# A change to a kernel

A Trainium2 kernel in raw Bass. Each change is traced through the code before it is run; then its result is given, and at the end why.

## The inputs

From the reference program:

~~~python
kernel_name = 'mk_lm_tower_d1_tok_ids768_r4_317f6e'
~~~

The reference program's inputs, by name, type and shape:

~~~text
x: int32 [16, 128]
mask_BS_i1_0: int32 [16, 128]
L0_tok_tok_table: float32 [30522, 192]
L0_tok_seg_table: float32 [2, 192]
L0_tok_pos_table: float32 [128, 192]
L0_tok_gamma: float32 [192]
L0_tok_beta: float32 [192]
L0_attn_qA: float32 [192, 48]
L0_attn_qB: float32 [48, 192]
L0_attn_kA: float32 [192, 48]
L0_attn_kB: float32 [48, 192]
L0_attn_vA: float32 [192, 48]
L0_attn_vB: float32 [48, 192]
L0_attn_o_w: float32 [192, 192]
L0_ffn_w_fc: float32 [768, 192]
L0_ffn_b_fc: float32 [768]
L0_ffn_w_proj: float32 [192, 768]
L0_ffn_b_proj: float32 [192]
L0_ffn_alpha_e: float32 [3]
L0_ffn_alpha_r: float32 [3]
~~~

## The kernel

This version passes the check below. Parts that the changes do not touch are left out, as marked.

~~~python
import concourse.bass as bass
from concourse import mybir
from contextlib import ExitStack
B, T, D = 16, 128, 192
HEADS, HD = 6, 32
# ... lines 6 to 11 stand in the diff
GROUP = 4
NG = B // GROUP
GT = GROUP * T
HC = HID // 128
EPS = 1e-5
MASKED = -1e30
SCALE = float(HD) ** -0.5
EMBEDS, RATIOS = (96, 144, 192), (2, 3, 4)
NC9 = len(EMBEDS) * len(RATIOS)
# ... lines 21 to 32 stand in the diff
        def sb(name, shape, dt=fp32):
            return ctx.enter_context(nc.sbuf_tensor(name, shape, dt))
        def sem(name):
            return ctx.enter_context(nc.semaphore(name))
        ids_sb = sb("ids_sb", [T, B], mybir.dt.int32)
        seg_i = sb("seg_i", [T, B], mybir.dt.int32)
        seg_f = sb("seg_f", [T, B])
        seg_rows = sb("seg_rows", [T, 2 * D])
        seg_diff = sb("seg_diff", [T, D])
# ... lines 42 to 63 stand in the diff
        ident = sb("ident", [128, 128])
        ident_b = sb("ident_b", [128, 128], bf16)
        causal = sb("causal", [128, T], bf16)
        half_neg = sb("half_neg", [T, 1])
        eps_sb = sb("eps_sb", [T, 1])
        H = sb("H", [T, B * D])
        seg_add = sb("seg_add", [T, D])
        emb_sum = sb("emb_sum", [T, D])
        bn = [sb(f"bn{k}", [T, 6]) for k in range(3)]
        mv = [sb(f"mv{k}", [T, 2]) for k in range(3)]
# ... lines 74 to 80 stand in the diff
        qkT = sb("qkT", [KH, 4 * T])
        vaug = sb("vaug", [T, B * HEADS * VW])
        smax = sb("smax", [T, HEADS])
        nmax = sb("nmax", [T, HEADS])
        p = sb("p", [T, HEADS * T])
        pT = sb("pT", [T, HEADS * T])
        rsum = sb("rsum", [T, HEADS])
# ... lines 88 to 95 stand in the diff
        ps_s = pb("ps_s", HPB)
        s_bank = [ps_s[:, j * PB:(j + 1) * PB] for j in range(HPB)]
        s_all = ps_s[:, :].rearrange("p (j n) -> p j n", j=HPB)[:, :, 0:2 * T]
        ps_w = [ps_qk, ps_v, *s_bank, ps_pv]
        ps_c = [ps_ow, ps_x]
        ps_h = [ps_x, *s_bank[:2]]
        ps_y = [ps_qk, ps_v, ps_pv, ps_ow]
        ids_in = sem("ids_in")
        emb_in = sem("emb_in")
        attn_in = sem("attn_in")
        rope_in = sem("rope_in")
        ffn_in = sem("ffn_in")
        tok_in = [sem(f"tok_in{b}") for b in range(B)]
        tok_rows = sem("tok_rows")
        pool_c = sem("pool_c")
# ... lines 111 to 117 stand in the diff
        emb_done = sem("emb_done")
        stats = [sem(f"stats{k}") for k in range(3)]
        rstd_done = [sem(f"rstd_done{k}") for k in range(3)]
        ve_done = [sem(f"ve_done{k}") for k in range(3)]
        bn_done = [sem(f"bn_done{k}") for k in range(3)]
        seg_added = sem("seg_added")
        emb_summed = sem("emb_summed")
        scaled = sem("scaled")
        h1_done = sem("h1_done")
        rope_parts = sem("rope_parts")
        smax_done = sem("smax_done")
# ... lines 129 to 134 stand in the diff
        qk_ps = sem("qk_ps")
        v_ps = sem("v_ps")
        v_done = sem("v_done")
        qk_done = sem("qk_done")
        qkT_ps = sem("qkT_ps")
        qkT_done = sem("qkT_done")
        s_ps = sem("s_ps")
        max_done = sem("max_done")
        p_done = sem("p_done")
        pT_ps = sem("pT_ps")
        pT_done = sem("pT_done")
        pv_ps = sem("pv_ps")
        o_done = sem("o_done")
# ... lines 148 to 160 stand in the diff
        def row(t, b):
            return t[:, bass.ts(b, D)]
        def pipeline(eng, step, after=None):
            for t in range(FIRST, STEADY[0]):
                step(t)
                if after:
                    after(t)
            with eng.Fori(STEADY[0], STEADY[1]) as t:
# ... lines 169 to 174 stand in the diff
            eng.wait_ge(sem, count)
        def is_row(t, d):
# ... lines 177 to 182 stand in the diff
            sp.dma_start(seg_i[:, :], seg).then_inc(emb_in, 16)
            sp.dma_start(seg_rows[:, :], seg_table.partition_broadcast(T)).then_inc(emb_in, 16)
            sp.dma_start(pos_sb[:, :], pos_table).then_inc(emb_in, 16)
            sp.dma_start(gamma_sb[:, :], gamma.partition_broadcast(T)).then_inc(emb_in, 16)
# ... lines 187 to 201 stand in the diff
            def gather(b):
                pool.indirect_dma_start(out=row(H, b), out_offset=None, in_=tok_table,
                                        in_offset=bass.IndirectOffsetOnAxis(ap=ids_sb[:, b:b + 1], axis=0))\
                    .then_inc(tok_in[b], 16)
            for b in range(AHEAD):
                gather(b)
# ... lines 208 to 214 stand in the diff
            pool.wait_ge(pool_c, 7)
            for m in (ident, ident_b):
                pool.affine_select(out=m[:, :], in_=m[:, :], compare_op=ALU.not_equal, fill=1.0, base=0,
# ... lines 218 to 224 stand in the diff
                pool.wait_ge(ve_done[k], b + 1)
# ... lines 226 to 258 stand in the diff
                pool.tensor_tensor(rows, rows, b1[:, :].unsqueeze(1).to_broadcast([T, GROUP, D]), ALU.add)\
                    .then_inc(res_done, 1)
        @block.scalar
        def _(act):
            act.dma_start(projA[:, :], qkvA).then_inc(attn_in, 16)
# ... lines 264 to 285 stand in the diff
                    act.copy(vaug[:, bass.ts(b, HEADS * VW)].rearrange("p (h e) -> p h e", e=VW)[:, :, 0:HD],
                             ps_v[:, 0:D].rearrange("p (h e) -> p h e", e=HD)).then_inc(v_done, 1)
                if is_row(t, LAG_S):
                    b = t - LAG_S
                    act.wait_ge(max_done, b + 1)
                    if later(t, LAG_S):
                        act.wait_ge(pT_ps, b)
                    for h in range(HEADS):
                        e = act.activation(p[:, h * T:(h + 1) * T],
                                           s_bank[h // 2][:, (h % 2) * T:(h % 2 + 1) * T],
                                           ACT.Exp, bias=nmax[:, h:h + 1], scale=SCALE)
                    e.then_inc(p_done, 1)
                if is_row(t, -LEAD_LN1):
                    b = t + LEAD_LN1
# ... lines 300 to 306 stand in the diff
                    if later(t):
                        act.wait_ge(s_ps, b)
                    act.copy(qkT[:, :], ps_qk[0:KH, 0:4 * T]).then_inc(qkT_done, 1)
                if is_row(t, LAG_S):
                    b = t - LAG_S
                    act.wait_ge(pT_ps, b + 1)
                    if later(t, LAG_S):
                        act.wait_ge(pv_ps, b)
                    act.copy(pT[:, :].rearrange("p (j n) -> p j n", j=HPB), s_all).then_inc(pT_done, 1)
                if is_row(t, LAG_PV):
                    b = t - LAG_PV
                    act.wait_ge(oT_ps, b + 1)
                    if later(t, LAG_PV):
                        act.wait_ge(ow_ps, b)
                    act.copy(oT[:, :], ps_pv[0:KH, 0:2 * T]).then_inc(oT_done, 1)
# ... lines 322 to 338 stand in the diff
        @block.vector
        def _(dve):
            dve.wait_ge(emb_in, 5 * 16)
            dve.tensor_copy(seg_f[:, :], seg_i[:, :]).then_inc(seg_done, 1)
# ... lines 343 to 349 stand in the diff
                dve.bn_aggr(mv[k][:, :], bn[k][:, :]).then_inc(stats[k], 1)
            def normalize(k, b, dst, x, done):
# ... lines 352 to 377 stand in the diff
                    sp3 = sin_part[:, :].rearrange("p (h e) -> p h e", e=HD)
                    half = HD // 2
                    dve.wait_ge(qk_ps, b + 1)
                    if later(t, 0):
                        dve.wait_ge(qk_done, b)
                    dve.tensor_tensor(cos_part[:, :].rearrange("p (h e) -> p h e", e=HD), q3,
                                      cos_sb[:, :].unsqueeze(1).to_broadcast([T, 2 * HEADS, HD]), ALU.mult)\
                       .then_inc(rope_parts, 1)
                    dve.tensor_tensor(sp3[:, :, 0:half], q3[:, :, half:HD],
                                      sin_sb[:, 0:half].unsqueeze(1).to_broadcast([T, 2 * HEADS, half]),
                                      ALU.mult).then_inc(rope_parts, 1)
                    dve.tensor_tensor(sp3[:, :, half:HD], q3[:, :, 0:half],
                                      sin_sb[:, half:HD].unsqueeze(1).to_broadcast([T, 2 * HEADS, half]),
                                      ALU.mult).then_inc(rope_parts, 1)
                    dve.wait_ge(rope_parts, 3 * b + 3)
                    if later(t, 0):
                        dve.wait_ge(qkT_ps, b)
                    dve.tensor_tensor(qk[:, :], cos_part[:, :], sin_part[:, :], ALU.add).then_inc(qk_done, 1)
                if is_row(t, LAG_S):
                    b = t - LAG_S
# ... lines 398 to 402 left out
                    if later(t, LAG_S):
                        dve.wait_ge(p_done, b)
                    dve.tensor_scalar(nmax[:, :], smax[:, :], -SCALE, None, ALU.mult).then_inc(max_done, 1)
                if is_row(t, LAG_PV):
                    b = t - LAG_PV
                    pv3 = ps_pv[:, 0:HEADS * VW].rearrange("p (h e) -> p h e", e=VW)
                    dve.wait_ge(pv_ps, b + 1)
                    dve.reciprocal(rsum[:, :].unsqueeze(2), pv3[:, :, HD:VW]).then_inc(rsum_done, 1)
                    dve.wait_ge(rsum_done, b + 1)
                    if later(t, LAG_PV):
                        dve.wait_ge(oT_ps, b)
                    dve.tensor_tensor(o[:, :].rearrange("p (h e) -> p h e", e=HD), pv3[:, :, 0:HD],
                                      rsum[:, :].unsqueeze(2).to_broadcast([T, HEADS, HD]), ALU.mult)\
                       .then_inc(o_done, 1)
                if is_row(t, LAG_OW):
                    b = t - LAG_OW
                    dve.wait_ge(ow_ps, b + 1)
# ... lines 420 to 486 stand in the diff
                    if later(t, LAG_S):
                        pe.wait_ge(pT_done, b)
                    for c in range(2):
                        for j in range(HPB):
                            pe.matmul(s_bank[j][:, c * T:(c + 1) * T], ident_b[:, :], causal[:, :],
                                      start=True, stop=False)
                        for j in range(HPB):
                            part = slice(j * HD, (j + 1) * HD)
                            mm = pe.matmul(s_bank[j][:, c * T:(c + 1) * T], qkT[part, c * T:(c + 1) * T],
                                           qkT[part, (2 + c) * T:(3 + c) * T], start=False,
                                           stop=True)
                    mm.then_inc(s_ps, 1)
                if is_row(t, LAG_OW):
                    b = t - LAG_OW
                    pe.wait_ge(oT_done, b + 1)
                    if later(t, LAG_X2):
                        pe.wait_ge(x2T_done, b - 1)
                    elif later(t, LAG_OW):
                        pe.wait_ge(h1_done, b)
                    for c in range(2):
                        mm = pe.matmul(ps_ow[:, 0:D], oT[:, c * T:(c + 1) * T], wo_sb[:, c * D:(c + 1) * D],
                                       start=(c == 0), stop=(c == 1))
                    mm.then_inc(ow_ps, 1)
                if is_row(t, LAG_PV):
# ... lines 511 to 513 left out
                    if later(t, LAG_PV):
                        pe.wait_ge(oT_done, b)
                    for h in range(HEADS):
                        s = 2 * (h % HPB) + h // HPB
                        mm = pe.matmul(ps_pv[:, h * VW:(h + 1) * VW], pT[:, s * T:(s + 1) * T],
                                       vaug[:, bass.ds(b * (HEADS * VW) + h * VW, VW)], start=True, stop=True,
                                       skip_group_check=True)
                    mm.then_inc(pv_ps, 1)
                if is_row(t, 0):
                    b = t
                    pe.wait_ge(qk_done, b + 1)
                    for c in range(4):
                        mm = pe.transpose(ps_qk[0:KH, c * T:(c + 1) * T], qk[:, c * KH:(c + 1) * KH], ident[:, :])
                    mm.then_inc(qkT_ps, 1)
                if is_row(t, -LEAD_LN1):
                    b = t + LEAD_LN1
# ... lines 530 to 537 stand in the diff
                    pe.wait_ge(o_done, b + 1)
                    for c in range(2):
                        mm = pe.transpose(ps_pv[0:KH, c * T:(c + 1) * T], o[:, c * KH:(c + 1) * KH], ident[:, :])
                    mm.then_inc(oT_ps, 1)
                if is_row(t, LAG_X2):
                    b = t - LAG_X2
                    pe.wait_ge(x2_done, b + 1)
                    if not isinstance(b, int) or b + 1 < B:
# ... lines 546 to 553 stand in the diff
                    pe.wait_ge(p_done, b + 1)
                    for h in range(HEADS):
                        mm = pe.transpose(s_bank[h // 2][:, (h % 2) * T:(h % 2 + 1) * T],
                                          p[:, h * T:(h + 1) * T], ident[:, :])
                    mm.then_inc(pT_ps, 1)
            def coefficients(t):
                for n in COEF_STEPS.get(t, ()):
                    pe.wait_ge(mix_done, 2)
# ... lines 562 to 608 stand in the diff
    from concourse.bass_utils import run_bass_kernel_spmd
    a = {k: np.asarray(v) for k, v in inputs.items()}
    t = lambda k: a[k].T
    f = np.float32
    inv = f(1.0) / np.power(f(10000.0), np.arange(0, HD, 2, dtype=f) / f(HD))
    angle = np.outer(np.arange(T, dtype=f), inv).astype(f)
    cos, sin = np.cos(angle).astype(f), np.sin(angle).astype(f)
    arrays = {
        "ids": t("x"),
        "seg": t("mask_BS_i1_0"),
        "tok_table": a["L0_tok_tok_table"],
        "seg_table": a["L0_tok_seg_table"].reshape(-1),
# ... lines 621 to 636 stand in the diff
    }
    arrays = {k: np.ascontiguousarray(v) for k, v in arrays.items()}
    nc = bacc.Bacc("TRN2", target_bir_lowering=False, num_devices=1)
    args = [nc.dram_tensor(f"in_{k}", v.shape, mybir.dt.from_np(v.dtype), kind="ExternalInput").ap()
            for k, v in arrays.items()]
    out = nc.dram_tensor("out_0", (B, T, D), mybir.dt.float32, kind="ExternalOutput").ap()
# ... lines 643 to 645 left out
~~~

## The check

Each version is built for the chip and then run in the instruction-level simulator with its race detector on. The run must end, and the outputs must be finite and agree with the reference within bounds. A version can fail by a data race, a semaphore race, a deadlock, NaN or inf, wrong values, a read of memory that it has not written, or a refusal by the build. The simulator fills memory that was never written with NaN and refuses most reads of bytes that still belong to an earlier tile.

## Change 1, to the kernel above

~~~diff
--- before.py
+++ after.py
@@ -6,6 +6,8 @@
 RANK = 48
 HID = 768
 KH = D // 2
+KC = 2 * D // 128
+PARTS = [(k, 128, "hi") for k in range(KC)] + [(0, 128, "lo"), (1, D - 128, "lo")]
 HPB = HEADS // 2
 PB = 512
 VW = HD + 1
@@ -21,12 +23,18 @@
 LAG_S, LAG_PV, LAG_OW, LAG_X2 = 1, 2, 3, 4
 LEAD_EMB, LEAD_ST0, LEAD_LN0, LEAD_LN1 = 4, 3, 2, 1
 FIRST, LAST = -LEAD_EMB, B - 1 + LAG_X2
-COEF_STEPS = {0: range(0, 3), 1: range(3, 7), 2: range(7, 4 + HC + 1)}
-AHEAD = 3
+N0 = 2 * KC
+NCOEF = N0 + HC + 1
+COEF_STEPS = {0: range(0, 4), 1: range(4, 8), 2: range(8, NCOEF)}
+AHEAD = 4
+EARLY = 0
+SPLIT_STEPS = {B - LEAD_EMB: range(0, 4), B - LEAD_EMB + 1: range(4, N0 + 2),
+               B - LEAD_EMB + 2: range(N0 + 2, N0 + 4), B - LEAD_EMB + 3: range(N0 + 4, N0 + HC)}
 STEADY = (LAG_X2 + 1, B - LEAD_EMB)
+HID_STEP = B + LAG_S
 def lm_layer(nc, ids, seg, tok_table, seg_table, pos_table, gamma, beta, qkvA, qkvB, o_w,
              w_fc, b_fc, w_proj, b_proj, alpha_e, alpha_r, m_in, m_out, rope_cos, rope_sin, out):
-    fp32, bf16 = mybir.dt.float32, mybir.dt.bfloat16
+    fp32, bf16, f32r = mybir.dt.float32, mybir.dt.bfloat16, mybir.dt.float32r
     ALU, ACT, AX = mybir.AluOpType, mybir.ActivationFunctionType, mybir.AxisListType
     ctx = ExitStack()
     with ctx:
@@ -42,22 +50,22 @@
         pos_sb = sb("pos_sb", [T, D])
         gamma_sb = sb("gamma_sb", [T, D])
         beta_sb = sb("beta_sb", [T, D])
-        projA = sb("projA", [RANK, 3 * D])
+        projA = sb("projA", [RANK, 3 * 2 * D])
         projB = sb("projB", [RANK, 3 * D])
-        wqkv = sb("wqkv", [KH, 2 * 3 * D])
+        wqkv = {"hi": sb("wqkv_hi", [128, KC * 3 * D], f32r), "lo": sb("wqkv_lo", [128, 2 * 3 * D], f32r)}
         wo_sb = sb("wo_sb", [KH, 2 * D])
-        fc_raw = sb("fc_raw", [KH, 2 * HID])
-        w0 = sb("w0", [KH, 2 * HID])
-        proj_raw = sb("proj_raw", [128, HC * D])
+        w0 = sb("w0", [128, KC * HID])
+        w0_part = {"hi": sb("w0_hi", [128, KC * HID], f32r), "lo": sb("w0_lo", [128, 2 * HID], f32r)}
         w1 = sb("w1", [128, HC * D])
+        w1_parts = sb("w1_parts", [128, HC * 2 * D], f32r)
         bfc_sb = sb("bfc_sb", [128, HC])
         b0 = sb("b0", [128, HC])
         bproj_sb = sb("bproj_sb", [T, D])
         b1 = sb("b1", [T, D])
         alphas = sb("alphas", [NC9, 2])
-        m_in_sb = sb("m_in_sb", [NC9, D])
+        m_in_sb = sb("m_in_sb", [NC9, 2 * D])
         m_out_sb = sb("m_out_sb", [NC9, HID])
-        mix = sb("mix", [NC9, D + 1])
+        mix = sb("mix", [NC9, 2 * D + 1])
         ones9 = sb("ones9", [NC9, T])
         cos_sb = sb("cos_sb", [T, HD])
         sin_sb = sb("sin_sb", [T, HD])
@@ -74,7 +82,8 @@
         ve = [sb(f"ve{k}", [T, 1]) for k in range(3)]
         rstd = [sb(f"rstd{k}", [T, 1]) for k in range(3)]
         x1 = sb("x1", [T, D])
-        x1T = sb("x1T", [KH, 2 * T])
+        x1_parts = sb("x1_parts", [T, 2 * D])
+        x1T = sb("x1T", [128, KC * T], f32r)
         cos_part = sb("cos_part", [T, 2 * D])
         sin_part = sb("sin_part", [T, 2 * D])
         qk = sb("qk", [T, 2 * D])
@@ -88,8 +97,10 @@
         o = sb("o", [T, D])
         oT = sb("oT", [KH, 2 * T])
         x2 = sb("x2", [T, D])
-        x2T = sb("x2T", [KH, 2 * B * T])
-        hT = sb("hT", [128, HC * GT])
+        x2_parts = sb("x2_parts", [T, 2 * D])
+        x2T = sb("x2T", [128, KC * B * T], f32r)
+        h_act = [sb(f"h_act{k}", [128, GT]) for k in range(2)]
+        hT = {"hi": sb("hT_hi", [128, HC * GT], f32r), "lo": sb("hT_lo", [128, HC * GT], f32r)}
         def pb(name, banks=1):
             return ctx.enter_context(nc.psum_tensor(name, [128, banks * PB], fp32))
         ps_qk, ps_v, ps_pv, ps_ow, ps_x = (pb(f"ps_{n}")[:, :] for n in ("qk", "v", "pv", "ow", "x"))
@@ -111,7 +122,10 @@
         consts_done = sem("consts_done")
         seg_done = sem("seg_done")
         wqkv_ps = sem("wqkv_ps")
-        wqkv_done = sem("wqkv_done")
+        wqkv_hi = sem("wqkv_hi")
+        wqkv_lo = sem("wqkv_lo")
+        w_hi = sem("w_hi")
+        w_lo = sem("w_lo")
         mix_done = sem("mix_done")
         coef_ps = sem("coef_ps")
         coef_used = sem("coef_used")
@@ -129,6 +143,8 @@
         rsum_done = sem("rsum_done")
         norm0_done = sem("norm0_done")
         h0_done = sem("h0_done")
+        x1_norm = sem("x1_norm")
+        x1_hi = sem("x1_hi")
         x1_done = sem("x1_done")
         x1T_ps = sem("x1T_ps")
         x1T_done = sem("x1T_done")
@@ -148,13 +164,19 @@
         oT_ps = sem("oT_ps")
         oT_done = sem("oT_done")
         ow_ps = sem("ow_ps")
+        x2_norm = sem("x2_norm")
+        x2_hi = sem("x2_hi")
         x2_done = sem("x2_done")
         x2T_ps = sem("x2T_ps")
         x2T_done = sem("x2T_done")
         res_done = sem("res_done")
         h_ps = sem("h_ps")
         h_done = sem("h_done")
+        h_hi = sem("h_hi")
+        h_split = sem("h_split")
         h_used = sem("h_used")
+        row_ps = sem("row_ps")
+        half_added = sem("half_added")
         y_done = sem("y_done")
         stored = sem("stored")
         block = ctx.enter_context(nc.Block())
@@ -169,6 +191,8 @@
                 step(t)
             for t in range(STEADY[1], LAST + 1):
                 step(t)
+                if after:
+                    after(t)
         def wait_apart(eng, sem, count):
             if not isinstance(count, int):
                 eng.wait_ge(sem, 1)
@@ -177,6 +201,25 @@
             return not isinstance(t, int) or 0 <= t - d < B
         def later(t, d=0):
             return not isinstance(t, int) or t - d >= 1
+        def early(t):
+            return isinstance(t, int) and t < EARLY
+        def embed(eng, b):
+            eng.tensor_tensor(seg_add[:, :], seg_diff[:, :],
+                              seg_f[:, bass.ds(b, 1)].to_broadcast([T, D]), ALU.mult).then_inc(seg_added, 1)
+            wait_apart(eng, seg_added, b + 1)
+            eng.tensor_tensor(emb_sum[:, :], seg_add[:, :], pos_sb[:, :], ALU.add).then_inc(emb_summed, 1)
+            wait_apart(eng, emb_summed, b + 1)
+            eng.wait_ge(tok_rows, b + 1)
+            eng.tensor_tensor(row(H, b), row(H, b), emb_sum[:, :], ALU.add).then_inc(emb_done, 1)
+        def scale_shift(eng, b):
+            wait_apart(eng, norm0_done, b + 1)
+            eng.tensor_tensor(row(H, b), row(H, b), gamma_sb[:, :], ALU.mult).then_inc(scaled, 1)
+            wait_apart(eng, scaled, b + 1)
+            eng.tensor_tensor(row(H, b), row(H, b), beta_sb[:, :], ALU.add).then_inc(h0_done, 1)
+        def first_chunks(t):
+            return range(2 * (t - HID_STEP), 2 * (t - HID_STEP) + 2) if t >= HID_STEP else ()
+        def chunk0(k, half):
+            return slice(k * HID + half * HID // 2, k * HID + (half + 1) * HID // 2)
         @block.sync
         def _(sp):
             sp.dma_start(ids_sb[:, :], ids).then_inc(ids_in, 16)
@@ -187,15 +230,28 @@
             sp.dma_start(beta_sb[:, :], beta.partition_broadcast(T)).then_inc(emb_in, 16)
             sp.dma_start(cos_sb[:, :], rope_cos).then_inc(rope_in, 16)
             sp.dma_start(sin_sb[:, :], rope_sin).then_inc(rope_in, 16)
+            sp.dma_start(alphas[:, 0:1], alpha_e).then_inc(ffn_in, 16)
+            sp.dma_start(alphas[:, 1:2], alpha_r).then_inc(ffn_in, 16)
+            sp.dma_start(m_in_sb[:, :], m_in).then_inc(ffn_in, 16)
+            sp.dma_start(m_out_sb[:, :], m_out).then_inc(ffn_in, 16)
+            sp.dma_start(bfc_sb[:, :], b_fc).then_inc(ffn_in, 16)
+            sp.dma_start(bproj_sb[:, :], b_proj.partition_broadcast(T)).then_inc(ffn_in, 16)
+            sp.dma_start(w0[:, :].rearrange("p (k n) -> p k n", k=KC),
+                         w_fc.rearrange("(k p) n -> p k n", p=128)).then_inc(ffn_in, 16)
+            sp.dma_start(w1[:, :].rearrange("p (c n) -> p c n", c=HC),
+                         w_proj.rearrange("(c p) n -> p c n", p=128)).then_inc(ffn_in, 16)
             for b in range(B):
                 sp.wait_ge(tok_in[b], 16)
                 sp.sem_inc(tok_rows, 1)
-            with sp.Fori(0, NG) as g:
+            with sp.Fori(0, NG - 1) as g:
                 sp.wait_ge(y_done, g * GROUP + GROUP)
                 sp.dma_start(out[bass.ts(g, GROUP), :, :].rearrange("b t d -> t b d"),
                              H[:, bass.ts(g, GROUP * D)].rearrange("t (b d) -> t b d", d=D))\
                   .then_inc(stored, 16)
-            sp.wait_ge(stored, 16 * NG)
+            for b in range(B - GROUP, B):
+                sp.wait_ge(y_done, b + 1)
+                sp.dma_start(out[b, :, :], row(H, b)).then_inc(stored, 16)
+            sp.wait_ge(stored, 16 * (NG - 1 + GROUP))
         @block.gpsimd
         def _(pool):
             pool.wait_ge(ids_in, 16)
@@ -208,7 +264,7 @@
             pool.memset(ident[:, :], 0.0).then_inc(pool_c, 1)
             pool.memset(ident_b[:, :], 0.0).then_inc(pool_c, 1)
             pool.memset(causal[:, :], 0.0).then_inc(pool_c, 1)
-            pool.memset(vaug[:, :], 1.0).then_inc(pool_c, 1)
+            pool.memset(vaug[:, :].rearrange("p (n e) -> p n e", e=VW)[:, :, HD:VW], 1.0).then_inc(pool_c, 1)
             pool.memset(half_neg[:, :], -0.5).then_inc(pool_c, 1)
             pool.memset(eps_sb[:, :], EPS).then_inc(pool_c, 1)
             pool.memset(ones9[:, :], 1.0).then_inc(pool_c, 1)
@@ -218,7 +274,6 @@
                                    pattern=[[-1, 128]], channel_multiplier=1).then_inc(consts_done, 1)
             pool.affine_select(out=causal[:, :], in_=causal[:, :], compare_op=ALU.is_ge, fill=MASKED, base=0,
                                pattern=[[-1, T]], channel_multiplier=1).then_inc(consts_done, 1)
-            pool.wait_ge(seg_done, 3)
             def inv_std(k, b):
                 wait_apart(pool, stats[k], b + 1)
                 pool.tensor_tensor(ve[k][:, :], mv[k][:, 1:2], eps_sb[:, :], ALU.add).then_inc(ve_done[k], 1)
@@ -226,33 +281,34 @@
                 pool.tensor_tensor(rstd[k][:, :], ve[k][:, :], half_neg[:, :], ALU.pow)\
                     .then_inc(rstd_done[k], 1)
             def step(t):
-                if is_row(t, -LEAD_LN0):
-                    b = t + LEAD_LN0
-                    wait_apart(pool, norm0_done, b + 1)
-                    pool.tensor_tensor(row(H, b), row(H, b), gamma_sb[:, :], ALU.mult).then_inc(scaled, 1)
-                    wait_apart(pool, scaled, b + 1)
-                    pool.tensor_tensor(row(H, b), row(H, b), beta_sb[:, :], ALU.add).then_inc(h0_done, 1)
+                if is_row(t, -LEAD_LN0) and not early(t):
+                    scale_shift(pool, t + LEAD_LN0)
                 if is_row(t, -LEAD_ST0):
                     inv_std(0, t + LEAD_ST0)
-                if is_row(t, -LEAD_EMB):
-                    b = t + LEAD_EMB
-                    pool.tensor_tensor(seg_add[:, :], seg_diff[:, :],
-                                       seg_f[:, bass.ds(b, 1)].to_broadcast([T, D]), ALU.mult)\
-                        .then_inc(seg_added, 1)
-                    wait_apart(pool, seg_added, b + 1)
-                    pool.tensor_tensor(emb_sum[:, :], seg_add[:, :], pos_sb[:, :], ALU.add)\
-                        .then_inc(emb_summed, 1)
-                    wait_apart(pool, emb_summed, b + 1)
-                    pool.wait_ge(tok_rows, b + 1)
-                    pool.tensor_tensor(row(H, b), row(H, b), emb_sum[:, :], ALU.add).then_inc(emb_done, 1)
+                if is_row(t, -LEAD_EMB) and not early(t):
+                    if isinstance(t, int) and t == EARLY:
+                        pool.wait_ge(emb_done, t + LEAD_EMB)
+                    embed(pool, t + LEAD_EMB)
                 if is_row(t, LAG_OW):
                     inv_std(2, t - LAG_OW)
                 if is_row(t, -LEAD_LN0):
                     inv_std(1, t + LEAD_LN0)
-            def more_rows(t):
-                for b in range(AHEAD + (t - FIRST) * 2, min(AHEAD + (t - FIRST) * 2 + 2, B)):
+            def between(t):
+                begin = AHEAD + (t - FIRST if t < 0 else -FIRST + 2 * t)
+                for b in range(begin, min(begin + (1 if t < 0 else 2), B)):
                     gather(b)
-            pipeline(pool, step, more_rows)
+                for n in SPLIT_STEPS.get(t, ()):
+                    pool.wait_ge(w_hi, n + 1)
+                    if n < 4:
+                        w, rows = chunk0(n // 2, n % 2), 128 if n < 2 else D - 128
+                        pool.tensor_tensor(w0_part["lo"][0:rows, w], w0[0:rows, w],
+                                           w0_part["hi"][0:rows, w].bitcast(fp32), ALU.subtract).then_inc(w_lo, 1)
+                    elif n >= N0:
+                        m = n - N0
+                        pool.tensor_tensor(w1_parts[:, (2 * m + 1) * D:(2 * m + 2) * D], w1[:, m * D:(m + 1) * D],
+                                           w1_parts[:, 2 * m * D:(2 * m + 1) * D].bitcast(fp32), ALU.subtract)\
+                            .then_inc(w_lo, 1)
+            pipeline(pool, step, between)
             with pool.Fori(0, NG) as g:
                 wait_apart(pool, x2_done, g * GROUP + GROUP)
                 rows = H[:, bass.ts(g, GROUP * D)].rearrange("t (b d) -> t b d", d=D)
@@ -264,22 +320,25 @@
             act.dma_start(projB[:, :], qkvB).then_inc(attn_in, 16)
             act.dma_start(wo_sb[:, :].rearrange("p (c n) -> p c n", c=2),
                           o_w.rearrange("(c p) n -> p c n", p=KH)).then_inc(attn_in, 16)
-            act.dma_start(alphas[:, 0:1], alpha_e).then_inc(ffn_in, 16)
-            act.dma_start(alphas[:, 1:2], alpha_r).then_inc(ffn_in, 16)
-            act.dma_start(m_in_sb[:, :], m_in).then_inc(ffn_in, 16)
-            act.dma_start(m_out_sb[:, :], m_out).then_inc(ffn_in, 16)
-            act.dma_start(fc_raw[:, :].rearrange("p (c n) -> p c n", c=2),
-                          w_fc.rearrange("(c p) n -> p c n", p=KH)).then_inc(ffn_in, 16)
-            act.dma_start(proj_raw[:, :].rearrange("p (c n) -> p c n", c=HC),
-                          w_proj.rearrange("(c p) n -> p c n", p=128)).then_inc(ffn_in, 16)
-            act.dma_start(bfc_sb[:, :], b_fc).then_inc(ffn_in, 16)
-            act.dma_start(bproj_sb[:, :], b_proj.partition_broadcast(T)).then_inc(ffn_in, 16)
-            for n in range(6):
+            for n in range(2 * KC):
+                w = slice(n // 2 * 3 * D + n % 2 * 2 * D, n // 2 * 3 * D + (2 + n % 2) * D)
                 act.wait_ge(wqkv_ps, n + 1)
-                c, j = n % 2, n // 2
-                act.copy(wqkv[:, c * 3 * D + j * D:c * 3 * D + (j + 1) * D], ps_w[n][0:KH, 0:D])\
-                   .then_inc(wqkv_done, 1)
+                act.copy(wqkv["hi"][:, w], ps_w[n][:, 0:(2 - n % 2) * D]).then_inc(wqkv_hi, 1)
+            def high_part(dst, x):
+                return act.copy(dst[:, 0:D].bitcast(f32r), x[:, :])
             def step(t):
+                if is_row(t, LAG_X2):
+                    b = t - LAG_X2
+                    act.wait_ge(x2_norm, b + 1)
+                    if later(t, LAG_X2):
+                        act.wait_ge(x2T_ps, b)
+                    high_part(x2_parts, x2).then_inc(x2_hi, 1)
+                if is_row(t, -LEAD_LN1):
+                    b = t + LEAD_LN1
+                    act.wait_ge(x1_norm, b + 1)
+                    if later(t, -LEAD_LN1):
+                        act.wait_ge(x1T_ps, b)
+                    high_part(x1_parts, x1).then_inc(x1_hi, 1)
                 if is_row(t, 0):
                     b = t
                     act.wait_ge(v_ps, b + 1)
@@ -300,7 +359,7 @@
                     act.wait_ge(x1T_ps, b + 1)
                     if later(t, -LEAD_LN1):
                         act.wait_ge(qk_ps, b)
-                    act.copy(x1T[:, :], ps_v[0:KH, 0:2 * T]).then_inc(x1T_done, 1)
+                    act.copy(x1T[:, :], ps_v[:, 0:KC * T]).then_inc(x1T_done, 1)
                 if is_row(t, 0):
                     b = t
                     act.wait_ge(qkT_ps, b + 1)
@@ -322,17 +381,27 @@
                 if is_row(t, LAG_X2):
                     b = t - LAG_X2
                     act.wait_ge(x2T_ps, b + 1)
-                    act.copy(x2T[:, :].rearrange("p (c n) -> p c n", c=2)[:, :, bass.ts(b, T)],
-                             ps_ow[0:KH, 0:2 * T].rearrange("p (c n) -> p c n", c=2)).then_inc(x2T_done, 1)
-            pipeline(act, step)
+                    act.copy(x2T[:, :].rearrange("p (k n) -> p k n", k=KC)[:, :, bass.ts(b, T)],
+                             ps_ow[:, 0:KC * T].rearrange("p (k n) -> p k n", k=KC)).then_inc(x2T_done, 1)
             def gelu(g, m):
                 act.wait_ge(h_ps, g * HC + m + 1)
-                if later(g, 0):
-                    act.wait_ge(h_used, (g - 1) * HC + m + 1)
-                act.activation(hT[:, m * GT:(m + 1) * GT], ps_h[m % 3][:, :], ACT.Gelu_apprx_tanh,
+                if m >= 2 or later(g, 0):
+                    act.wait_ge(h_split, g * HC + m - 1)
+                act.activation(h_act[m % 2][:, :], ps_h[m % 3][:, :], ACT.Gelu_apprx_tanh,
                                bias=b0[:, m:m + 1]).then_inc(h_done, 1)
-            for m in range(HC):
-                gelu(0, m)
+            def between(t):
+                for n in SPLIT_STEPS.get(t, ()):
+                    act.wait_ge(coef_used, NCOEF)
+                    if n < N0:
+                        w = chunk0(n // 2, n % 2)
+                        act.copy(w0_part["hi"][:, w], w0[:, w]).then_inc(w_hi, 1)
+                    else:
+                        m = n - N0
+                        act.copy(w1_parts[:, 2 * m * D:(2 * m + 1) * D], w1[:, m * D:(m + 1) * D])\
+                           .then_inc(w_hi, 1)
+                for m in first_chunks(t):
+                    gelu(0, m)
+            pipeline(act, step, between)
             with act.Fori(1, NG) as g:
                 for m in range(HC):
                     gelu(g, m)
@@ -343,7 +412,7 @@
             dve.tensor_tensor(pos_sb[:, :], pos_sb[:, :], seg_rows[:, 0:D], ALU.add).then_inc(seg_done, 1)
             dve.tensor_tensor(seg_diff[:, :], seg_rows[:, D:2 * D], seg_rows[:, 0:D], ALU.subtract)\
                .then_inc(seg_done, 1)
-            dve.wait_ge(rope_in, 2 * 16)
+            dve.wait_ge(seg_done, 3)
             def layer_stats(k, b, x):
                 dve.bn_stats(bn[k][:, :], x).then_inc(bn_done[k], 1)
                 wait_apart(dve, bn_done[k], b + 1)
@@ -352,26 +421,35 @@
                 dve.wait_ge(rstd_done[k], b + 1)
                 dve.tensor_scalar(dst, x, mv[k][:, 0:1], rstd[k][:, 0:1], ALU.subtract, ALU.mult)\
                    .then_inc(done, 1)
+            def low_part(dst, x, hi, b):
+                dve.wait_ge(hi, b + 1)
+                return dve.tensor_tensor(dst[:, D:2 * D].bitcast(f32r), x[:, :], dst[:, 0:D], ALU.subtract)
             def step(t):
                 if is_row(t, -LEAD_LN0):
                     b = t + LEAD_LN0
                     normalize(0, b, row(H, b), row(H, b), norm0_done)
+                    if early(t):
+                        scale_shift(dve, b)
                 if is_row(t, LAG_X2):
                     b = t - LAG_X2
-                    if later(t, LAG_X2):
-                        dve.wait_ge(x2T_ps, b)
-                    normalize(2, b, x2[:, :], row(H, b), x2_done)
+                    normalize(2, b, x2[:, :], row(H, b), x2_norm)
                 if is_row(t, -LEAD_LN1):
                     b = t + LEAD_LN1
-                    if later(t, -LEAD_LN1):
-                        dve.wait_ge(x1T_ps, b)
-                    normalize(1, b, x1[:, :], row(H, b), x1_done)
+                    normalize(1, b, x1[:, :], row(H, b), x1_norm)
+                if is_row(t, -LEAD_EMB) and early(t):
+                    embed(dve, t + LEAD_EMB)
                 if is_row(t, -LEAD_ST0):
                     b = t + LEAD_ST0
                     wait_apart(dve, emb_done, b + 1)
                     if later(t, -LEAD_ST0):
                         dve.wait_ge(norm0_done, b)
                     layer_stats(0, b, row(H, b))
+                if is_row(t, LAG_X2):
+                    b = t - LAG_X2
+                    low_part(x2_parts, x2, x2_hi, b).then_inc(x2_done, 1)
+                if is_row(t, -LEAD_LN1):
+                    b = t + LEAD_LN1
+                    low_part(x1_parts, x1, x1_hi, b).then_inc(x1_done, 1)
                 if is_row(t, 0):
                     b = t
                     q3 = ps_qk[:, 0:2 * D].rearrange("p (h e) -> p h e", e=HD)
@@ -420,67 +498,107 @@
                     dve.tensor_tensor(row(H, b), row(H, b), ps_ow[:, 0:D], ALU.add).then_inc(h1_done, 1)
                     wait_apart(dve, h1_done, b + 1)
                     if later(t, LAG_OW):
-                        dve.wait_ge(x2_done, b)
+                        dve.wait_ge(x2_norm, b)
                     layer_stats(2, b, row(H, b))
                 if is_row(t, -LEAD_LN0):
                     b = t + LEAD_LN0
                     wait_apart(dve, h0_done, b + 1)
                     if later(t, -LEAD_LN0):
-                        dve.wait_ge(x1_done, b)
+                        dve.wait_ge(x1_norm, b)
                     layer_stats(1, b, row(H, b))
             def mix_weights(t):
-                if t == FIRST:
+                if t == -1:
                     dve.wait_ge(ffn_in, 8 * 16)
-                    dve.tensor_scalar(mix[:, 0:D], m_in_sb[:, :], alphas[:, 0:1], alphas[:, 1:2],
+                    dve.tensor_scalar(mix[:, 0:2 * D], m_in_sb[:, :], alphas[:, 0:1], alphas[:, 1:2],
                                       ALU.mult, ALU.mult).then_inc(mix_done, 1)
-                    dve.tensor_tensor(mix[:, D:D + 1], alphas[:, 0:1], alphas[:, 1:2], ALU.mult)\
+                    dve.tensor_tensor(mix[:, 2 * D:2 * D + 1], alphas[:, 0:1], alphas[:, 1:2], ALU.mult)\
                        .then_inc(mix_done, 1)
                 for n in COEF_STEPS.get(t, ()):
                     dve.wait_ge(coef_ps, n + 1)
                     src = ps_c[n % 2]
-                    if n < 4:
-                        w = slice(n * HID // 2, (n + 1) * HID // 2)
-                        dve.tensor_tensor(w0[:, w], fc_raw[:, w], src[0:KH, 0:HID // 2], ALU.mult)\
+                    if n < N0:
+                        w = chunk0(n // 2, n % 2)
+                        dve.tensor_tensor(w0[:, w], w0[:, w], src[:, 0:HID // 2], ALU.mult)\
                            .then_inc(coef_used, 1)
-                    elif n < 4 + HC:
-                        m = n - 4
+                    elif n < N0 + HC:
+                        m = n - N0
                         w = slice(m * D, (m + 1) * D)
-                        dve.tensor_tensor(w1[:, w], proj_raw[:, w], src[:, 0:D], ALU.mult)
+                        dve.tensor_tensor(w1[:, w], w1[:, w], src[:, 0:D], ALU.mult)
                         dve.tensor_tensor(b0[:, m:m + 1], bfc_sb[:, m:m + 1], src[:, D:D + 1], ALU.mult)\
                            .then_inc(coef_used, 1)
                     else:
                         dve.tensor_tensor(b1[:, :], bproj_sb[:, :], src[:, 0:D], ALU.mult)\
                            .then_inc(coef_used, 1)
-            pipeline(dve, step, mix_weights)
-            with dve.Fori(0, NG) as g:
+            def split_hidden(g, m):
+                w, x = slice(m * GT, (m + 1) * GT), h_act[m % 2][:, :]
+                dve.wait_ge(h_done, g * HC + m + 1)
+                if later(g, 0):
+                    dve.wait_ge(h_used, (g - 1) * HC + m + 1)
+                dve.tensor_copy(hT["hi"][:, w], x).then_inc(h_hi, 1)
+                dve.wait_ge(h_hi, g * HC + m + 1)
+                dve.tensor_tensor(hT["lo"][:, w], x, hT["hi"][:, w].bitcast(fp32), ALU.subtract)\
+                   .then_inc(h_split, 1)
+            def fold_low_parts():
+                for n in range(4):
+                    rows = slice(0, 128 if n < 2 else D - 128)
+                    w = slice(n // 2 * 3 * D + n % 2 * 2 * D, n // 2 * 3 * D + (2 + n % 2) * D)
+                    dve.wait_ge(wqkv_hi, n + 1)
+                    dve.tensor_tensor(wqkv["lo"][rows, w], ps_w[n][rows, 0:(2 - n % 2) * D],
+                                      wqkv["hi"][rows, w].bitcast(fp32), ALU.subtract).then_inc(wqkv_lo, 1)
+            def between(t):
+                if t == FIRST:
+                    fold_low_parts()
+                if t == -1:
+                    dve.wait_ge(rope_in, 2 * 16)
+                mix_weights(t)
+                for m in first_chunks(t):
+                    split_hidden(0, m)
+            pipeline(dve, step, between)
+            def residual(g, r):
+                x = row(H, g * GROUP + r)
+                dve.tensor_tensor(x, x, ps_y[r][:, 0:D], ALU.add).then_inc(half_added, 1)
+                dve.wait_ge(half_added, g * GROUP + r + 1)
+                dve.tensor_tensor(x, x, ps_y[r][:, D:2 * D], ALU.add).then_inc(y_done, 1)
+            with dve.Fori(0, NG - 1) as g:
+                for m in range(HC):
+                    split_hidden(g + 1, m)
                 dve.wait_ge(h_used, g * HC + HC)
                 dve.wait_ge(res_done, g + 1)
                 for r in range(GROUP):
-                    x = H[:, bass.ds(g * (GROUP * D) + r * D, D)]
-                    dve.tensor_tensor(x, x, ps_y[r][:, 0:D], ALU.add).then_inc(y_done, 1)
+                    residual(g, r)
+            dve.wait_ge(res_done, NG)
+            for r in range(GROUP):
+                dve.wait_ge(row_ps, r + 1)
+                residual(NG - 1, r)
         @block.tensor
         def _(pe):
             pe.wait_ge(attn_in, 3 * 16)
-            for n in range(6):
-                c, j = n % 2, n // 2
-                pe.matmul(ps_w[n][0:KH, 0:D], projA[:, j * D + c * KH:j * D + (c + 1) * KH],
-                          projB[:, j * D:(j + 1) * D], start=True, stop=True).then_inc(wqkv_ps, 1)
+            for n in range(2 * KC):
+                k = n // 2
+                for i, j in enumerate((0, 1) if n % 2 == 0 else (2,)):
+                    mm = pe.matmul(ps_w[n][:, i * D:(i + 1) * D],
+                                   projA[:, j * 2 * D + k * 128:j * 2 * D + (k + 1) * 128],
+                                   projB[:, j * D:(j + 1) * D], start=True, stop=True)
+                mm.then_inc(wqkv_ps, 1)
             pe.wait_ge(consts_done, 3)
-            pe.wait_ge(wqkv_done, 6)
+            pe.wait_ge(wqkv_hi, 2 * KC)
+            pe.wait_ge(wqkv_lo, 4)
+            def split_matmul(dst, lhsT, rhs):
+                for i, (k, rows, part) in enumerate(PARTS):
+                    mm = pe.matmul(dst, lhsT(k, rows, part), rhs(k, rows, part), start=(i == 0),
+                                   stop=(i == len(PARTS) - 1))
+                return mm
             def step(t):
                 if is_row(t, 0):
                     b = t
                     pe.wait_ge(x1T_done, b + 1)
-                    for c in range(2):
-                        mm = pe.matmul(ps_v[:, 0:D], x1T[:, c * T:(c + 1) * T],
-                                       wqkv[:, c * 3 * D + 2 * D:(c + 1) * 3 * D], start=(c == 0), stop=(c == 1))
-                    mm.then_inc(v_ps, 1)
+                    x1_chunk = lambda k, rows, part: x1T[0:rows, k * T:(k + 1) * T]
+                    split_matmul(ps_v[:, 0:D], x1_chunk, lambda k, rows, part:
+                                 wqkv[part][0:rows, (3 * k + 2) * D:(3 * k + 3) * D]).then_inc(v_ps, 1)
                     if later(t, 0):
                         pe.wait_ge(qkT_done, b)
-                    for c in range(2):
-                        mm = pe.matmul(ps_qk[:, 0:2 * D], x1T[:, c * T:(c + 1) * T],
-                                       wqkv[:, c * 3 * D:c * 3 * D + 2 * D], start=(c == 0), stop=(c == 1))
-                    mm.then_inc(qk_ps, 1)
+                    split_matmul(ps_qk[:, 0:2 * D], x1_chunk, lambda k, rows, part:
+                                 wqkv[part][0:rows, 3 * k * D:(3 * k + 2) * D]).then_inc(qk_ps, 1)
                 if is_row(t, LAG_S):
                     b = t - LAG_S
                     pe.wait_ge(qkT_done, b + 1)
@@ -530,8 +648,9 @@
                     pe.wait_ge(x1_done, b + 1)
                     if later(t, -LEAD_LN1):
                         pe.wait_ge(v_done, b)
-                    for c in range(2):
-                        mm = pe.transpose(ps_v[0:KH, c * T:(c + 1) * T], x1[:, c * KH:(c + 1) * KH], ident[:, :])
+                    for k in range(KC):
+                        mm = pe.transpose(ps_v[:, k * T:(k + 1) * T], x1_parts[:, k * 128:(k + 1) * 128],
+                                          ident[:, :])
                     mm.then_inc(x1T_ps, 1)
                 if is_row(t, LAG_PV):
                     b = t - LAG_PV
@@ -546,8 +665,9 @@
                         pe.wait_ge(h1_done, b + 2)
                     else:
                         pe.wait_ge(x2T_done, b)
-                    for c in range(2):
-                        mm = pe.transpose(ps_ow[0:KH, c * T:(c + 1) * T], x2[:, c * KH:(c + 1) * KH], ident[:, :])
+                    for k in range(KC):
+                        mm = pe.transpose(ps_ow[:, k * T:(k + 1) * T], x2_parts[:, k * 128:(k + 1) * 128],
+                                          ident[:, :])
                     mm.then_inc(x2T_ps, 1)
                 if is_row(t, LAG_S):
                     b = t - LAG_S
@@ -562,47 +682,59 @@
                     if n >= 2:
                         pe.wait_ge(coef_used, n - 1)
                     dst = ps_c[n % 2]
-                    if n < 4:
-                        c, k, w = n // 2, n % 2, HID // 2
-                        mm = pe.matmul(dst[0:KH, 0:w], mix[:, c * KH:(c + 1) * KH],
-                                       m_out_sb[:, k * w:(k + 1) * w], start=True, stop=True)
-                    elif n < 4 + HC:
-                        m = n - 4
-                        mm = pe.matmul(dst[:, 0:D + 1], m_out_sb[:, m * 128:(m + 1) * 128], mix[:, :],
+                    if n < N0:
+                        k, half = n // 2, n % 2
+                        mm = pe.matmul(dst[:, 0:HID // 2], mix[:, k * 128:(k + 1) * 128],
+                                       m_out_sb[:, half * HID // 2:(half + 1) * HID // 2], start=True, stop=True)
+                    elif n < N0 + HC:
+                        m = n - N0
+                        mm = pe.matmul(dst[:, 0:D + 1], m_out_sb[:, m * 128:(m + 1) * 128], mix[:, D:2 * D + 1],
                                        start=True, stop=True)
                     else:
                         mm = pe.matmul(dst[:, 0:D], ones9[:, :], mix[:, 0:D], start=True, stop=True)
                     mm.then_inc(coef_ps, 1)
                 if t == LAG_OW - 1:
-                    pe.wait_ge(coef_used, 4 + HC + 1)
-            pipeline(pe, step, coefficients)
-            pe.wait_ge(x2T_done, B)
+                    pe.wait_ge(coef_used, NCOEF)
             def hidden(g, m, n):
                 if not isinstance(n, int) or n >= 3:
                     pe.wait_ge(h_done, n - 2)
-                for c in range(2):
-                    mm = pe.matmul(ps_h[m % 3][:, :], w0[:, c * HID + m * 128:c * HID + (m + 1) * 128],
-                                   x2T[:, bass.ds(g * GT + c * (B * T), GT)], start=(c == 0), stop=(c == 1))
-                mm.then_inc(h_ps, 1)
-            def result(g, m):
-                pe.wait_ge(h_done, g * HC + m + 1)
-                if m == 0 and later(g, 0):
-                    pe.wait_ge(y_done, g * GROUP)
-                for r in range(GROUP):
-                    mm = pe.matmul(ps_y[r][:, 0:D], hT[:, m * GT + r * T:m * GT + (r + 1) * T],
-                                   w1[:, m * D:(m + 1) * D], start=(m == 0), stop=(m == HC - 1))
-                mm.then_inc(h_used, 1)
-            for m in range(HC):
-                hidden(0, m, m)
+                split_matmul(ps_h[m % 3][:, :],
+                             lambda k, rows, part: w0_part[part][0:rows, k * HID + m * 128:k * HID + (m + 1) * 128],
+                             lambda k, rows, part: x2T[0:rows, bass.ds(g * GT + k * (B * T), GT)])\
+                    .then_inc(h_ps, 1)
+            def result(g, m, rows=range(GROUP)):
+                for r in rows:
+                    if m == 0 and later(g, 0):
+                        pe.wait_ge(y_done, (g - 1) * GROUP + r + 1)
+                    w = slice(m * GT + r * T, m * GT + (r + 1) * T)
+                    pe.matmul(ps_y[r][:, 0:2 * D], hT["hi"][:, w], w1_parts[:, 2 * m * D:(2 * m + 2) * D],
+                              start=(m == 0), stop=(m == HC - 1), skip_group_check=True)
+                    mm = pe.matmul(ps_y[r][:, 0:D], hT["lo"][:, w], w1_parts[:, 2 * m * D:(2 * m + 1) * D],
+                                   start=False, stop=(m == HC - 1), skip_group_check=True)
+                return mm
+            def between(t):
+                coefficients(t)
+                if t == HID_STEP:
+                    pe.wait_ge(w_hi, N0 + HC)
+                    pe.wait_ge(w_lo, 4 + HC)
+                for m in first_chunks(t):
+                    hidden(0, m, m)
+            pipeline(pe, step, between)
+            pe.wait_ge(x2T_done, B)
             def overlapped(g):
                 for m in range(HC):
                     hidden(g + 1, m, (g + 1) * HC + m)
-                    result(g, m)
+                    pe.wait_ge(h_split, g * HC + m + 1)
+                    result(g, m).then_inc(h_used, 1)
             overlapped(0)
             with pe.Fori(1, NG - 1) as g:
                 overlapped(g)
-            for m in range(HC):
-                result(NG - 1, m)
+            for r in range(GROUP):
+                for m in range(HC):
+                    if r == 0:
+                        pe.wait_ge(h_split, (NG - 1) * HC + m + 1)
+                    mm = result(NG - 1, m, [r])
+                mm.then_inc(row_ps, 1)
 def kernel(**inputs):
     import numpy as np
     import concourse.bacc as bacc
@@ -621,16 +753,16 @@
         "pos_table": a["L0_tok_pos_table"][:T],
         "gamma": a["L0_tok_gamma"],
         "beta": a["L0_tok_beta"],
-        "qkvA": np.concatenate([t("L0_attn_qA"), t("L0_attn_kA"), t("L0_attn_vA")], axis=1),
+        "qkvA": np.concatenate([t(f"L0_attn_{w}A") for w in "qqkkvv"], axis=1),
         "qkvB": np.concatenate([a["L0_attn_qB"], a["L0_attn_kB"], a["L0_attn_vB"]], axis=1),
         "o_w": a["L0_attn_o_w"],
-        "w_fc": t("L0_ffn_w_fc"),
+        "w_fc": np.concatenate([t("L0_ffn_w_fc")] * 2, axis=0),
         "b_fc": a["L0_ffn_b_fc"].reshape(HC, 128).T,
         "w_proj": t("L0_ffn_w_proj"),
         "b_proj": a["L0_ffn_b_proj"],
         "alpha_e": np.repeat(a["L0_ffn_alpha_e"], len(RATIOS))[:, None],
         "alpha_r": np.tile(a["L0_ffn_alpha_r"], len(EMBEDS))[:, None],
-        "m_in": np.array([[d < e for d in range(D)] for e in EMBEDS for _ in RATIOS], dtype=f),
+        "m_in": np.array([[d % D < e for d in range(2 * D)] for e in EMBEDS for _ in RATIOS], dtype=f),
         "m_out": np.array([[h < r * e for h in range(HID)] for e in EMBEDS for r in RATIOS], dtype=f),
         "rope_cos": np.concatenate([cos, cos], axis=1),
         "rope_sin": np.concatenate([-sin, sin], axis=1),
~~~

### Trace

**Step 1. Hunks in order.**
- Constants: `KC` = 3, `PARTS` has five entries (three hi, two lo of 128 and 64 rows), `N0` = 6, `NCOEF` = 13, `AHEAD` = 4, `EARLY` = 0, `SPLIT_STEPS`, `HID_STEP` = 17.
- SBUF: `wqkv`, `w0_part`, `w1_parts`, `x1T`, `x2T`, `hT` become float32r; `x1_parts`, `x2_parts`, `h_act` are new; `fc_raw` and `proj_raw` go.
- Semaphores: hi/lo counters, `x1_norm`, `x2_norm`, `h_split`, `row_ps`, `half_added`.
- `pipeline` calls `after` in the tail too; `embed` and `scale_shift` run on DVE or Pool.
- SP: eight `ffn_in` loads, last group stored row by row.
- Pool: narrower `vaug` memset, gathers, low weight parts. ACT: high parts, early GELU. DVE: low parts, `split_hidden`, two-half residual. PE: `split_matmul`, early `hidden`, row-wise last group.
- Host: duplicated `qkvA`, `w_fc`, `m_in`.

**Step 2. Does the split add up, and do shapes fit?** `x1_parts` holds hi at 0:192 and lo at 192:384, so three transposes give `x1T` rows hi then lo. The hi weights are duplicated ("qqkkvv" gives 1152 columns = `3 * 2 * D`), so chunks 0..2 yield hi·Whi + lo·Whi. The lo entries use chunk 0 with 128 rows and chunk 1 with 64 rows, exactly the 192 hi rows, against Wlo. `w_fc` is 384 rows, matching `k=KC`. `mix` has 385 columns; the bias slice `D:2 * D + 1` has 193, matching `dst[:, 0:D + 1]`. For the output, `ps_y[:, 0:2D]` accumulates hi·[Whi|Wlo] and `0:D` also takes lo·Whi; `residual` adds both halves. The arithmetic is complete up to lo·lo.

**Step 3. Operand legality.** Both operands of every split matmul are float32r, produced by ACT or DVE writes in that dtype. Outputs of 384, 192 and 512 columns fit a 2 KiB bank, the limit the Trainium skill sets for one matmul. DVE in `fold_low_parts` reads one PSUM tensor and one SBUF tensor. Pool's new operands are all SBUF. SBUF sums to about 170 KiB per partition, well under 208. The names "wqkv_hi" and "wqkv_lo" serve both a tensor and a semaphore; they are different kinds of object, and no printed line shows them sharing a table.

**Step 4. Weight fold.** For n = 0, PE writes q and k to `ps_qk`; n = 1 writes v to `ps_v`; up to n = 5 in `ps_pv`. ACT copies after `wqkv_ps` n+1, and DVE reads bank n only after `wqkv_hi` n+1, so ACT is then on another bank. DVE gives four `wqkv_lo`; n = 2, 3 use 64 rows. PE waits for 6 and 4 before its first step. No bank is rewritten early.

**Step 5. Moved embedding: can two engines' increments meet one wait?** `early(t)` holds for t = -4..-1. DVE embeds b = 0..3 and scales b = 0, 1. Pool at t = 0 first waits `norm0_done` 3, which DVE reaches only after waiting `h0_done` 2 in `layer_stats(1, 1)`. So Pool's `scaled` and `h0_done` increments follow DVE's two. Pool then waits `emb_done` 4 before raising `seg_added` to 5. The removed Pool wait on `seg_done` is covered by that wait, since DVE itself waits `seg_done` 3. Pool reads `gamma_sb` through `norm0_done`, behind DVE's `emb_in` wait. The shared buffers change owner in order.

**Step 6. Gathers.** The prologue issues 0..3; t = -4..-1 issue 4..7; t = 0..3 issue 8,9 / 10,11 / 12,13 / 14,15; t = 4 and the tail give empty ranges. Pool's embed of b = 4 at t = 0 needs gather 4, issued at t = -4. Each row is gathered once.

**Step 7. Hi/lo hand-off of x1 and x2, and a cycle?** At t = -1, DVE `normalize(1, 0)` raises `x1_norm`; ACT copies hi; DVE waits `x1_hi` 1 and writes lo, `x1_done` 1; PE transposes, `x1T_ps` 1. At t = 0, ACT waits `x1T_ps` 1 before overwriting hi, and DVE's lo write follows that through `x1_hi` 2. Overwriting `x1` is safe against ACT's copy because DVE had already waited for the previous `x1_hi`. The x2 chain has the same edges from t = 4. ACT puts both high parts first in its step, before waits on that step's `v_ps` or `max_done`, and DVE's normalizations come before its rope wait. No circular wait appears. `H` in Pool's bias add waits `x2_done`, later than the normalize that read it.

**Step 8. Coefficients.** `mix` is written at DVE t = -1 and PE waits `mix_done` 2 at t = 0. The 13 steps split as 0-3, 4-7, 8-12; PE rewrites a `ps_c` bank after `coef_used` n-1. At t = 2 it waits 13, before `ps_ow` serves LAG_OW at t = 3. `rope_in` is waited at t = -1, before rope at t = 0.

**Step 9. Weight splits.** At t = 12..15 ACT raises `w_hi` to 12 after `coef_used` 13. Pool raises `w_lo` for n = 0..3 and 6..11, giving 10 = `4 + HC`. PE at t = 17 waits 12 and 10. Counts agree.

**Step 10. Early hidden chunks: does `ps_h` hit live scores?** At t = 17 chunks 0, 1 go to `ps_x` and bank 0 of `ps_s`. The last reader is ACT's `pT` copy for b = 15 at t = 16. The lines for LAG_PV's first wait are left out. The printed LAG_OW wait at t = 17, b = 14, `pe.wait_ge(oT_done, b + 1)`, is 15, and that copy follows the `pT` copy on ACT at t = 16; the Trainium skill says ScalarE's queue is strict FIFO. `ps_x` was freed by `coef_used`. `x2T` rows 0..3 are covered by `x2T_done` 13. Chunk 3 at t = 18 waits `h_done` 1, which ACT gives after its step 17.

**Step 11. Steady FFN.** For global n, GELU waits `h_split` n-1, freeing `h_act[m % 2]`. DVE waits `h_used` n-5 before rewriting `hT`. PE's hidden waits `h_done` n-2, and result n-6 needs `h_split` n-5. At n = 6: hidden needs `h_done` 4, result needs `h_split` 1, then DVE's split 6 needs `h_used` 1. This advances. `result(1, 0)` waits `y_done` r+1; DVE gives it after `h_used` 6, all of group 0. `h_used` peaks at 18, the most DVE waits for. First use of `ps_y` follows `x2T_done` 16 and the earlier `oT_done` and `qkT_done` waits.

**Step 12. Last group and accumulation.** PE runs row r through six chunks, then raises `row_ps`; DVE reads that bank while PE writes another. The m = 0 wait is `y_done` 8+r+1. `start` is true only on the first full-width matmul in the bank, so no later `first_mm` clears the sums. SP stores three groups and four rows: 7·16 matches the final wait.

**Step 13. `vaug`.** Pool fills only column HD of each head; ACT writes 0:HD before PV. PE's `consts_done` 3 follows `pool_c` 7.

**Step 14. Weighing.** Nothing traced fails. The riskiest new access is the write of chunk 1 into score bank 0 at t = 17, closed by PE's `oT_done` 15 wait and ACT's order. A residue remains in builder rules for float32r and the repeated names. The forecast is a pass.

Verdict before the run: it passes the check (chance of passing: 82 in 100).

### Result

The version passed the check.

## Why change 1 passed

A near version failed with a data race:

~~~text
RaceCondition: Single-core race (core 0)
READ(seg_diff) without proper synchronization with prior op WRITE(seg_diff) which is DVE instruction #3, but this READ is only synchronized with DVE instructions through #0.
Prior Instruction I-898 : DVE TensorTensor out=[dt.float32@seg_diff_set:[[192, 128], [1, 192]]] in=[dt.float32@seg_rows_set+192:[[384, 128], [1, 192]], dt.float32@seg_rows_set:[[384, 128], [1, 192]]] op=AluOpType.subtract  update:S[seg_done]++1
[cut]
~~~

From that version to this one:

~~~diff
--- before.py
+++ after.py
@@ -413,11 +413,5 @@
             dve.tensor_tensor(seg_diff[:, :], seg_rows[:, D:2 * D], seg_rows[:, 0:D], ALU.subtract)\
                .then_inc(seg_done, 1)
-            for n in range(4):
-                rows = slice(0, 128 if n < 2 else D - 128)
-                w = slice(n // 2 * 3 * D + n % 2 * 2 * D, n // 2 * 3 * D + (2 + n % 2) * D)
-                dve.wait_ge(wqkv_hi, n + 1)
-                dve.tensor_tensor(wqkv["lo"][rows, w], ps_w[n][rows, 0:(2 - n % 2) * D],
-                                  wqkv["hi"][rows, w].bitcast(fp32), ALU.subtract).then_inc(wqkv_lo, 1)
-            dve.wait_ge(rope_in, 2 * 16)
+            dve.wait_ge(seg_done, 3)
             def layer_stats(k, b, x):
                 dve.bn_stats(bn[k][:, :], x).then_inc(bn_done[k], 1)
@@ -545,5 +539,16 @@
                 dve.tensor_tensor(hT["lo"][:, w], x, hT["hi"][:, w].bitcast(fp32), ALU.subtract)\
                    .then_inc(h_split, 1)
+            def fold_low_parts():
+                for n in range(4):
+                    rows = slice(0, 128 if n < 2 else D - 128)
+                    w = slice(n // 2 * 3 * D + n % 2 * 2 * D, n // 2 * 3 * D + (2 + n % 2) * D)
+                    dve.wait_ge(wqkv_hi, n + 1)
+                    dve.tensor_tensor(wqkv["lo"][rows, w], ps_w[n][rows, 0:(2 - n % 2) * D],
+                                      wqkv["hi"][rows, w].bitcast(fp32), ALU.subtract).then_inc(wqkv_lo, 1)
             def between(t):
+                if t == FIRST:
+                    fold_low_parts()
+                if t == -1:
+                    dve.wait_ge(rope_in, 2 * 16)
                 mix_weights(t)
                 for m in first_chunks(t):
~~~

The weak place is `embed`. With `EARLY = 0`, `early(t)` holds for t = -4 to -1, so DVE itself runs the first four embeddings. At t = -4 its first instruction in `step` multiplies `seg_diff[:, :]`, a tile DVE wrote a few instructions earlier.

The line that keeps this right is `dve.wait_ge(seg_done, 3)`. Its count covers all three writes: `seg_f`, the sum into `pos_sb`, and `seg_diff`. Pool loses its own `pool.wait_ge(seg_done, 3)`, but before its own first embedding, at t = 0, it waits `emb_done` 4, which DVE raises only after its four embeddings.

The near version has `dve.wait_ge(rope_in, 2 * 16)` and four `wqkv_hi` waits there, none on `seg_done`. Its message names the `seg_diff` subtraction as unsynchronised, DVE instruction #3, with the reader covered only through #0. The reader is cut off; it is likely the DVE multiply at t = -4.

The rule is the message's: a read needs proper synchronization with the earlier write, here a wait that covers that write. The Trainium skill's VectorE page agrees that order on one engine does not make a read after a write safe. It also measured that one intervening DVE op removed the staleness, and four subtractions stood between here, so the checker is stricter; harm on a chip was not run.

The trace in hindsight. The forecast was right. Step 5 came nearest: it names the deciding wait, "DVE itself waits seg_done 3", but only to cover Pool's removed wait. It never asked whether DVE's own first read of `seg_diff` was ordered behind DVE's write.

Step 3 is false in "produced by ACT or DVE writes": Pool writes the low halves of `w0_part` and `w1_parts`, ten writes, as step 9 itself counts.

Step 10 rests on the printed LAG_OW wait and on ACT's queue order, since the LAG_PV wait is left out. The pass settles for the build the doubts over float32r builder rules and the repeated names `wqkv_hi` and `wqkv_lo`.

To carry over. When work moves to the engine that produced its inputs, check that this engine has a wait that covers the write, or an explicit drain, before the first read: the wait the former engine held does not move with the code, and program order on VectorE is neither.
